# A change to a kernel

A Trainium2 kernel in Tile for eight cores. Each change is traced through the code before it is run; then its result is given, and at the end why.

## The inputs

From the reference program:

~~~python
kernel_name = 'mk_conv_preact_d2_conv_nhwc256_r2_d50e73'
~~~

The reference program's inputs, by name, type and shape, before any split over the cores:

~~~text
x: bfloat16 [32, 56, 56, 128]
L0_conv_qkv_weight: bfloat16 [384, 128]
L0_conv_qkv_bias: bfloat16 [384]
L0_conv_proj_weight: bfloat16 [128, 128]
L0_conv_proj_bias: bfloat16 [128]
L0_conv_rel_pos_table: bfloat16 [169, 8]
L1_conv_w: bfloat16 [3, 3, 128, 128]
L1_conv_pruning_mask: bfloat16 [1152, 128]
~~~

## The kernel

This version passes the check below.

~~~python
import ml_dtypes
import numpy as np
from concourse import bass, mybir
from concourse.libnrt import PhysicalAddress
from concourse.replica_groups import get_dma_mask_from_physical, logical_to_physical_core_id
BF = mybir.dt.bfloat16
F32 = mybir.dt.float32
ACTF = mybir.ActivationFunctionType
ALU = mybir.AluOpType
NI = 4
def input_shard_spec():
    return {"x": (("core_a", "core_b", "hbm"), None, None, None)}
def _consts():
    even = np.zeros((128, 2), np.float32)
    for p in range(128):
        even[p, (p // 16) % 2] = 1.0
    avg = np.zeros((128, 128), np.float32)
    for p in range(128):
        g = p // 4
        avg[p, 4 * g:4 * g + 4] = 0.25
    mask = np.zeros((128, 2, 4, 49), np.float32)
    lab = lambda i, last: (1 if i < 4 else 2) if last else 0
    for var in range(2):
        for pair in range(4):
            for w in range(2):
                wj = 2 * pair + w
                l = np.array([3 * lab(r, var == 1) + lab(c, wj == 7) for r in range(7) for c in range(7)])
                mask[64 * w:64 * w + 49, var, pair, :] = np.where(l[:, None] != l[None, :], -100.0, 0.0)
    ones = np.zeros((128, 2, 32), np.float32)
    ones[:, 0, :16] = 1.0
    ones[:, 1, 16:] = 1.0
    sel = np.zeros((85, 128), np.float32)
    for w in range(2):
        for m in range(49):
            sel[(6 - m // 7) * 13 + 6 - m % 7, 64 * w + m] = 1.0
    return even, avg, mask.reshape(128, -1), ones.reshape(128, -1), sel
def kernel(tc, ins, outs):
    nc = tc.nc
    out = outs[0]
    x = ins["x"]
    V, S, T, G, SP = nc.vector, nc.scalar, nc.tensor, nc.gpsimd, nc.sync
    even, avg_, mask_, ones_, sel_ = _consts()
    cb_d = nc.inline_tensor(np.concatenate([np.eye(128, dtype=np.float32), ones_, mask_], 1).astype(ml_dtypes.bfloat16), name="c_bf")
    cf_d = nc.inline_tensor(np.concatenate([avg_, even], 1).astype(np.float32), name="c_f")
    sel_d = nc.inline_tensor(sel_.astype(ml_dtypes.bfloat16), name="c_sel")
    chunks = [(i, 0, 7) for i in range(NI - 1)] + [(NI - 1, 0, 3), (NI - 1, 3, 5), (NI - 1, 5, 7)]
    land = [nc.dram_tensor(f"land{k}", (8, b1 - b0, 112, 512), BF) for k, (i, b0, b1) in enumerate(chunks)]
    WORD = [7, 0, 1, 2, 3, 4, 5, 6]
    NB = 8 * NI
    from contextlib import ExitStack
    ctx = ExitStack()
    with ctx:
        cst = ctx.enter_context(tc.tile_pool(name="cst", bufs=1))
        wk = ctx.enter_context(tc.tile_pool(name="wk", bufs=2))
        sm = ctx.enter_context(tc.tile_pool(name="sm", bufs=4))
        ps_s = ctx.enter_context(tc.tile_pool(name="ps_s", bufs=2, space=bass.MemoryType.PSUM))
        ps_o = ctx.enter_context(tc.tile_pool(name="ps_o", bufs=1, space=bass.MemoryType.PSUM))
        ps_m = ctx.enter_context(tc.tile_pool(name="ps_m", bufs=2, space=bass.MemoryType.PSUM))
        mm = lambda: ps_m.tile([128, 512], F32, name="mm")
        xT = [cst.tile([128, 3136], BF, name=f"xT{i}") for i in range(NI)]
        NXW = 4
        xw = [cst.tile([128, 8, 64], BF, name=f"xw{i}") for i in range(NXW)]
        x1 = [cst.tile([128, 3136], BF, name=f"x1_{i}") for i in range(NI)]
        xh = [cst.tile([128, 58, 60], BF, name=f"xh{i}") for i in range(2)]
        ob = [cst.tile([112, 7, 512], BF, name=f"ob{i}") for i in range(NI)]
        vE = [cst.tile([128, 4, 4, 32], BF, name=f"vE{i}") for i in range(2)]
        vO = [cst.tile([128, 4, 4, 32], BF, name=f"vO{i}") for i in range(2)]
        cb = cst.tile([128, 128 + 64 + 392], BF, name="cb")
        cf = cst.tile([128, 130], F32, name="cf")
        wT = cst.tile([128, 384], BF, name="wT")
        pT = cst.tile([128, 128], BF, name="pT")
        tabr = cst.tile([85, 85, 8], BF, name="tabr")
        selb = cst.tile([85, 128], BF, name="selb")
        qkvb = cst.tile([128, 3], BF, name="qkvb")
        prb = cst.tile([128, 1], BF, name="prb")
        w_s = cst.tile([128, 9, 128], BF, name="w_s")
        m_s = cst.tile([128, 9, 128], BF, name="m_s")
        kw = cst.tile([128, 9, 128], BF, name="kw")
        epst = cst.tile([128, 1], F32, name="epst")
        onesf = cst.tile([128, 128], F32, name="onesf")
        SP.dma_start_transpose(out=xT[0][:, :], in_=x[0].rearrange("r c h -> (r c) h"))
        S.dma_start(out=cf[:], in_=cf_d[:])
        S.dma_start(out=cb[:], in_=cb_d[:])
        S.dma_start(out=selb[:], in_=sel_d[:])
        tt = ins["L0_conv_rel_pos_table"][:, :]
        S.dma_start(out=tabr[:].rearrange("p k h -> p (k h)"), in_=bass.AP(tensor=tt.tensor, offset=tt.offset, ap=[[8, 85], [1, 680]]))
        S.preload_act_table_set("natural_log_exp_and_others")
        G.dma_start(out=qkvb[:], in_=ins["L0_conv_qkv_bias"].rearrange("(t p) -> p t", p=128))
        G.dma_start(out=prb[:], in_=ins["L0_conv_proj_bias"].rearrange("(p t) -> p t", t=1))
        SP.dma_start_transpose(out=wT[:], in_=ins["L0_conv_qkv_weight"][:, :])
        SP.dma_start_transpose(out=pT[:], in_=ins["L0_conv_proj_weight"][:, :])
        for i in range(1, NI):
            SP.dma_start_transpose(out=xT[i][:, :], in_=x[i].rearrange("r c h -> (r c) h"))
        G.dma_start(out=w_s[:], in_=ins["L1_conv_w"].rearrange("a b i o -> i (a b) o"))
        G.dma_start(out=m_s[:], in_=ins["L1_conv_pruning_mask"].rearrange("(t i) o -> i t o", i=128))
        V.memset(epst[:], 1e-5)
        for t in xw:
            V.memset(t[:], 0.0)
        for t in vE + vO:
            V.memset(t[:], 0.0)
        ident = cb[:, 0:128]
        onesb = cb[:, 128:192].rearrange("p (a b) -> p a b", a=2)
        maskt = cb[:, 192:584].rearrange("p (a b c) -> p a b c", a=2, b=4)
        avg = cf[:, 0:128]
        evm = cf[:, 128:130]
        biasT = cst.tile([128, 2, 4, 4, 2, 49], BF, name="biasT")
        brel = cst.tile([128, 8, 49], BF, name="brel")
        def bias_setup():
            pbias = mm()
            T.matmul(pbias[:, :392].rearrange("p (h r c) -> p h r c", h=8, r=7), selb[:],
                     bass.AP(tensor=tabr[:].tensor, offset=tabr[:].offset, ap=[list(tabr[:].ap[0]), [1, 8], [104, 7], [8, 7]]), start=True, stop=True)
            S.copy(out=brel[:].rearrange("p h n -> p (h n)"), in_=pbias[:, :392])
        def bias_var(var):
            for hp in range(4):
                for par in range(2):
                    V.tensor_tensor(out=biasT[:, var, hp, :, par, :], in0=maskt[:, var],
                                    in1=brel[:, 2 * hp + par, :].unsqueeze(1).to_broadcast([128, 4, 49]), op=ALU.add)
        sc9 = cst.tile([128, 128], F32, name="sc9")
        scb = cst.tile([128, 128], F32, name="scb")
        def conv_w1():
            G.memset(onesf[:], 1.0 / 1152.0)
            for t in xh:
                G.memset(t[:, 0, :], 0.0)
                G.memset(t[:, 57, :], 0.0)
                G.memset(t[:, 1:57, 0:2], 0.0)
                G.memset(t[:, 1:57, 58:60], 0.0)
            V.tensor_reduce(out=sc9[:], in_=w_s[:].rearrange("p t o -> p o t"), axis=mybir.AxisListType.X, op=ALU.add, apply_absolute_value=True)
            S.activation(out=kw[:], in_=w_s[:], func=ACTF.Sign)
        def conv_w2():
            pss = mm()
            T.matmul(pss[:, :128], onesf[:], sc9[:], start=True, stop=True)
            V.tensor_copy(out=scb[:], in_=pss[:, :128])
        def conv_w3():
            V.tensor_tensor(out=kw[:], in0=kw[:], in1=m_s[:], op=ALU.mult)
            V.tensor_tensor(out=kw[:], in0=kw[:], in1=scb[:].unsqueeze(1).to_broadcast([128, 9, 128]), op=ALU.mult)
        stt = {}
        def bn_piece(key, src, k):
            if key not in stt:
                stt[key] = sm.tile([128, 7, 6], F32, name="st" + key[0], tag="st" + key[0])
            V.bn_stats(out=stt[key][:, k, :], in_=src[:, 448 * k:448 * k + 448])
        def bn_fin(key):
            mv = sm.tile([128, 2], F32, name="mv")
            V.bn_aggr(out=mv[:], in_=stt[key][:])
            me = sm.tile([128, 2], F32, name="me")
            V.tensor_copy(out=me[:, 0:1], in_=mv[:, 0:1])
            V.scalar_tensor_tensor(out=me[:, 1:2], in0=mv[:, 0:1], scalar=mv[:, 0:1], in1=mv[:, 1:2], op0=ALU.mult, op1=ALU.add)
            return me
        def gstat(me):
            pg = mm()
            T.matmul(pg[:, 0:2], avg, me[:], start=True, stop=True)
            gm = sm.tile([128, 2], F32, name="gm")
            V.tensor_copy(out=gm[:], in_=pg[:, 0:2])
            nm2 = sm.tile([128, 1], F32, name="nm2")
            V.tensor_scalar(out=nm2[:], in0=gm[:, 0:1], scalar1=gm[:, 0:1], scalar2=-1.0, op0=ALU.mult, op1=ALU.mult)
            V.tensor_scalar(out=nm2[:], in0=nm2[:], scalar1=gm[:, 1:2], scalar2=0.0, op0=ALU.add, op1=ALU.max)
            rs = sm.tile([128, 1], F32, name="rs")
            S.activation(out=rs[:], in_=nm2[:], func=ACTF.Ln, bias=epst[:])
            S.activation(out=rs[:], in_=rs[:], func=ACTF.Exp, scale=-0.5)
            return gm, rs
        def hilo(src, name):
            t = sm.tile([128, 2], BF, name=name)
            V.tensor_copy(out=t[:, 0:1], in_=src)
            V.tensor_tensor(out=t[:, 1:2], in0=src, in1=t[:, 0:1], op=ALU.subtract)
            return t
        prm = {}
        tmp = {}
        def prep_a(i):
            tmp[i] = bn_fin("a%d" % i)
        def prep_b(i):
            gm, rs = gstat(tmp[i])
            wf = cst.tile([128, 384], BF, name=f"wf{i % 2}", tag=f"wf{i % 2}")
            V.tensor_scalar(out=wf[:, 0:128], in0=wT[:, 0:128], scalar1=rs[:], scalar2=0.25, op0=ALU.mult, op1=ALU.mult)
            V.tensor_scalar(out=wf[:, 128:384], in0=wT[:, 128:384], scalar1=rs[:], scalar2=None, op0=ALU.mult)
            tmp[i] = (wf, hilo(gm[:, 0:1], "mh"))
        def prep_c(i):
            wf, mh = tmp[i]
            pq = mm()
            T.matmul(pq[:, 0:2], wf[:, 0:128], mh[:], start=True, stop=True)
            T.matmul(pq[:, 2:4], wf[:, 256:384], mh[:], start=True, stop=True)
            pc = sm.tile([128, 4], F32, name="pc")
            V.tensor_copy(out=pc[:], in_=pq[:, 0:4])
            qb = sm.tile([128, 1], F32, name="qb")
            V.scalar_tensor_tensor(out=qb[:], in0=qkvb[:, 0:1], scalar=0.25, in1=pc[:, 0:1], op0=ALU.mult, op1=ALU.subtract)
            V.tensor_tensor(out=qb[:], in0=qb[:], in1=pc[:, 1:2], op=ALU.subtract)
            qbo = sm.tile([128, 1], F32, name="qbo")
            V.tensor_tensor(out=qbo[:], in0=qb[:], in1=evm[:, 1:2], op=ALU.mult)
            vb = sm.tile([128, 1], F32, name="vb")
            V.scalar_tensor_tensor(out=vb[:], in0=qkvb[:, 2:3], scalar=pc[:, 2:3], in1=pc[:, 3:4], op0=ALU.subtract, op1=ALU.subtract)
            tmp[i] = hilo(vb[:], "vh")
            pb = sm.tile([128, 1], F32, name="pb")
            prm[i] = (wf, qb, qbo, pb)
        def prep_d(i):
            pp = mm()
            T.matmul(pp[:, 0:2], pT[:], tmp[i][:], start=True, stop=True)
            pb = prm[i][3]
            V.tensor_reduce(out=pb[:], in_=pp[:, 0:2], axis=mybir.AxisListType.X, op=ALU.add)
            V.tensor_tensor(out=pb[:], in0=pb[:], in1=prb[:], op=ALU.add)
        qes, kts, ptd, ond = {}, {}, {}, {}
        def xwin(n):
            i, wi = n // 8, WORD[n % 8]
            d = xw[n % NXW][:, :, 0:49].rearrange("p w (r c) -> p w r c", r=7)
            s = xT[i][:].rearrange("p (r c) -> p r c", r=56)
            rows = [(0, 7, 7 * wi + 3)] if wi < 7 else [(0, 4, 52), (4, 7, 0)]
            for r0, r1, a in rows:
                sr = s[:, a:a + r1 - r0]
                G.tensor_copy(out=d[:, 0:7, r0:r1], in_=sr[:, :, 3:52].rearrange("p r (w c) -> p w r c", c=7))
                G.tensor_copy(out=d[:, 7, r0:r1, 0:4], in_=sr[:, :, 52:56])
                G.tensor_copy(out=d[:, 7, r0:r1, 4:7], in_=sr[:, :, 0:3])
        def stage_q(n):
            wf, qb, qbo, pb = prm[n // 8]
            pq = mm()
            T.matmul(pq[:, :392].rearrange("p (w n) -> p w n", w=8), wf[:, 0:128], xw[n % NXW][:, :, 0:49], start=True, stop=True)
            qe = wk.tile([128, 2, 392], BF, name="qe")
            V.tensor_scalar(out=qe[:, 0, :], in0=pq[:, :392], scalar1=qb[:], scalar2=evm[:, 0:1], op0=ALU.add, op1=ALU.mult)
            S.activation(out=qe[:, 1, :], in_=pq[:, :392], func=ACTF.Identity, bias=qbo[:], scale=evm[:, 1:2])
            qes[n] = qe
        def stage_k(n):
            wf = prm[n // 8][0]
            pk = mm()
            T.matmul(pk[:, :392].rearrange("p (w n) -> p w n", w=8), wf[:, 128:256], xw[n % NXW][:, :, 0:49], start=True, stop=True)
            kt = wk.tile([128, 392], BF, name="kt")
            S.copy(out=kt[:], in_=pk[:, :392])
            kts[n] = kt
        def stage_v(n):
            wf = prm[n // 8][0]
            pv = mm()
            for pr in range(4):
                T.matmul(pv[:, pr * 128:(pr + 1) * 128], xw[n % NXW][:, 2 * pr:2 * pr + 2, :].rearrange("p a s -> p (a s)"), wf[:, 256:384], start=True, stop=True)
            ve, vo = vE[n % 2], vO[n % 2]
            pvv = pv[:].rearrange("p (a q d) -> p a q d", q=2, d=16)
            V.tensor_copy(out=ve[:].rearrange("p a h e -> p (a h) e")[:, :, 0:16], in_=pvv[:, :, 0, :])
            V.tensor_copy(out=vo[:].rearrange("p a h e -> p (a h) e")[:, :, 16:32], in_=pvv[:, :, 1, :])
        def stage_s(n, half):
            var = 1 if WORD[n % 8] == 7 else 0
            qe, kt = qes[n], kts[n]
            sp = ps_s.tile([128, 2, 512], F32, name="sp")
            for hh in range(2):
                T.matmul(sp[:113, hh, :392], ident[:113, :113], biasT[:113, var, 2 * half + hh].rearrange("p a b c -> p (a b c)"), start=True, stop=False, skip_group_check=True)
            for pr in range(4):
                for hh in range(2):
                    hp = 2 * half + hh
                    for w in range(2):
                        wn = 2 * pr + w
                        T.matmul(sp[64 * w:64 * w + 49, hh, pr * 98:(pr + 1) * 98].rearrange("p (a n) -> p a n", a=2), kt[32 * hp:32 * hp + 32, wn * 49:wn * 49 + 49],
                                 qe[32 * hp:32 * hp + 32, :, wn * 49:wn * 49 + 49], start=False, stop=(pr == 3), skip_group_check=True)
            pt = wk.tile([128, 2, 4, 2, 49], BF, name="pt", bufs=4)
            S.activation(out=pt[:113].rearrange("p h a b c -> p h (a b c)"), in_=sp[:113, :, :392], func=ACTF.Exp)
            ptd[n, half] = pt
        def stage_o(n):
            ve, vo = vE[n % 2], vO[n % 2]
            od = ps_o.tile([128, 2, 512], F32, name="od")
            for par in range(2):
                for hp in range(4):
                    for w in range(2):
                        T.matmul(od[32 * hp:32 * hp + 32, w, 256:452].rearrange("p (a n) -> p a n", a=4), onesb[64 * w:64 * w + 49, par, :],
                                 ptd[n, hp // 2][64 * w:64 * w + 49, hp % 2, :, par, :], start=(par == 0), stop=(par == 1), skip_group_check=True)
            for pr in range(4):
                for par in range(2):
                    for hp in range(4):
                        for w in range(2):
                            T.matmul(od[32 * hp:32 * hp + 32, w, pr * 49:pr * 49 + 49], (ve, vo)[par][64 * w:64 * w + 49, pr, hp, :],
                                     ptd[n, hp // 2][64 * w:64 * w + 49, hp % 2, pr, par, :], start=(par == 0), stop=(par == 1), skip_group_check=True)
            lt = wk.tile([128, 2, 196], F32, name="lt")
            S.activation(out=lt[:], in_=od[:, :, 256:452], func=ACTF.Ln)
            S.activation(out=lt[:], in_=lt[:], func=ACTF.Exp, scale=-1.0)
            on = wk.tile([128, 8, 49], BF, name="on")
            V.tensor_tensor(out=on[:].rearrange("p (a w) n -> p w a n", w=2), in0=od[:, :, 0:196].rearrange("p w (a n) -> p w a n", a=4),
                            in1=lt[:].rearrange("p w (a n) -> p w a n", a=4), op=ALU.mult)
            ond[n] = on
        def stage_p(n):
            i, wi = n // 8, WORD[n % 8]
            pb = prm[i][3]
            pj = mm()
            pv = pj[:, :392].rearrange("p (r c) -> p r c", r=7)
            ov = ond[n][:].rearrange("p w (r c) -> p w r c", r=7)
            T.matmul(pv[:, :, 3:52].rearrange("p r (w c) -> p r w c", c=7), pT[:], ov[:, 0:7].rearrange("p w r c -> p r w c"), start=True, stop=True)
            T.matmul(pv[:, :, 52:56], pT[:], ov[:, 7, :, 0:4], start=True, stop=True)
            T.matmul(pv[:, :, 0:3], pT[:], ov[:, 7, :, 4:7], start=True, stop=True)
            for r0, r1, d in [(0, 7, 7 * wi + 3)] if wi < 7 else [(0, 4, 52), (4, 7, 0)]:
                sl = slice(56 * d, 56 * (d + r1 - r0))
                V.scalar_tensor_tensor(out=x1[i][:, sl], in0=pj[:, 56 * r0:56 * r1], scalar=pb[:], in1=xT[i][:, sl], op0=ALU.add, op1=ALU.add)
            for k in {1: [0], 2: [1], 3: [2], 5: [3], 6: [4], 7: [5, 6]}.get(n % 8, []):
                bn_piece("b%d" % i, x1[i], k)
        def gn2_a(i):
            tmp["g", i] = bn_fin("b%d" % i)
        def gn2_b(i):
            gm, rs = gstat(tmp["g", i])
            nb = sm.tile([128, 1], F32, name="nb")
            V.tensor_scalar(out=nb[:], in0=gm[:, 0:1], scalar1=rs[:], scalar2=-1.0, op0=ALU.mult, op1=ALU.mult)
            V.tensor_scalar(out=xh[i % 2][:, 1:57, 2:58], in0=x1[i][:].rearrange("p (r c) -> p r c", r=56), scalar1=rs[:], scalar2=nb[:], op0=ALU.mult, op1=ALU.add)
        ys = {}
        def conv1(i, b):
            pc = mm()
            h = xh[i % 2]
            for t in range(9):
                T.matmul(pc[:, :448].rearrange("p (r c) -> p r c", r=8), kw[:, t, :], h[:, 8 * b + t // 3:8 * b + t // 3 + 8, 1 + t % 3:57 + t % 3], start=(t == 0), stop=(t == 8))
            y = wk.tile([128, 448], BF, name="y")
            V.tensor_tensor(out=y[:], in0=pc[:, :448], in1=x1[i][:, 448 * b:448 * b + 448], op=ALU.add)
            ys[i, b] = y
        def conv2(i, b):
            pt_ = ps_m.tile([112, 4, 128], BF, name="mmt", tag="mm")
            for j in range(4):
                T.transpose(out=pt_[:, j, :], in_=ys[i, b][:, j:j + 445:4], identity=ident)
            S.copy(out=ob[i][:, b, :], in_=pt_[:].rearrange("p j c -> p (j c)"))
        with tc.collective(replica_groups=[list(range(8))], shared_outs=[l[:] for l in land], sems=len(chunks)) as cc:
            def send(k):
                i, b0, b1 = chunks[k]
                src = ob[i][:, b0:b1, :]
                ov = lambda img: out[img, 8 * b0:8 * b1].rearrange("r c f -> (r c f)").rearrange("(b p f) -> p b f", p=112, f=512)
                lv = lambda r: land[k][r].rearrange("b p f -> (b p f)")
                for arm in tc.SwitchCoreId([mybir.EngineType.Pool, mybir.EngineType.SP], n=128):
                    rank = arm.logical % 8
                    base = arm.logical - rank
                    dphys = logical_to_physical_core_id(base)
                    dphys = getattr(dphys, "phys", dphys)
                    if rank == 0:
                        cc.wait_entry_barrier(synchronizes=[land[k][:]])
                        SP.dma_start(out=ov(i), in_=src)
                        inc = 0
                        for r in range(1, 8):
                            sp_ = logical_to_physical_core_id(base + r)
                            sp_ = getattr(sp_, "phys", sp_)
                            inc += bin(get_dma_mask_from_physical(sp_, dphys)).count("1")
                        cc.wait_inc(cc.sems[k], inc, acquire=[land[k][:]])
                        for r in range(1, 8):
                            SP.dma_start(out=out[NI * r + i, 8 * b0:8 * b1].rearrange("r c f -> (r c f)"), in_=lv(r))
                    else:
                        pa = PhysicalAddress.from_phys(dphys, node_id=arm.node_id_4)
                        cc.remote_dma(land[k][rank].rearrange("b p f -> p b f"), src, remote_sem=cc.sems[k], pid=pa.pnc, routing_id=pa.rid,
                                      dma_engine_mask=get_dma_mask_from_physical(int(arm) % 128, dphys))
            ck = {(i, b1): k for k, (i, b0, b1) in enumerate(chunks)}
            def conv2_send(i, b):
                conv2(i, b)
                if (i, b + 1) in ck:
                    send(ck[(i, b + 1)])
            early, late = {}, {}
            for i in range(1, NI):
                b = 8 * (i - 1)
                for j in range(4):
                    late.setdefault(b + j, []).append(lambda i=i, j=j: [bn_piece("a%d" % i, xT[i], k) for k in (2 * j, 2 * j + 1) if k < 7])
                late.setdefault(b + 3, []).append(lambda i=i: prep_a(i))
                early.setdefault(b + 4, []).append(lambda i=i: prep_b(i))
                early.setdefault(b + 5, []).append(lambda i=i: prep_c(i))
                early.setdefault(b + 6, []).append(lambda i=i: prep_d(i))
            for i in range(NI - 1):
                late.setdefault(8 * i + 8, []).append(lambda i=i: gn2_a(i))
                early.setdefault(8 * i + 9, []).append(lambda i=i: gn2_b(i))
            late.setdefault(2, []).append(conv_w1)
            late.setdefault(3, []).append(conv_w2)
            late.setdefault(4, []).append(conv_w3)
            late.setdefault(0, []).append(lambda: bias_var(0))
            cv = {8 * i + 10 + b: (i, b) for i in range(NI - 1) for b in range(7)}
            xwin(0)
            xwin(1)
            for k in range(7):
                bn_piece("a0", xT[0], k)
            prep_a(0)
            bias_setup()
            prep_b(0)
            prep_c(0)
            stage_q(0)
            stage_k(0)
            stage_v(0)
            bias_var(1)
            bias_var(0)
            prep_d(0)
            early.pop(0, None)
            late[0] = late[0][:-1]
            for n in range(NB):
                if n + 2 < NB:
                    xwin(n + 2)
                stage_s(n, 0)
                if n + 1 < NB:
                    stage_q(n + 1)
                stage_s(n, 1)
                if n + 1 < NB:
                    stage_k(n + 1)
                for f in early.get(n, []):
                    f()
                if n in cv:
                    conv1(*cv[n])
                if n + 1 < NB:
                    stage_v(n + 1)
                stage_o(n)
                if n in cv:
                    conv2_send(*cv[n])
                if n:
                    stage_p(n - 1)
                for f in late.get(n, []):
                    f()
            stage_p(NB - 1)
            gn2_a(NI - 1)
            conv1(*cv[NB])
            gn2_b(NI - 1)
            conv2_send(*cv[NB])
            conv1(NI - 1, 0)
            for b in range(1, 7):
                conv1(NI - 1, b)
                conv2_send(NI - 1, b - 1)
            conv2_send(NI - 1, 6)
~~~

## The check

Each version is built for the chip and then run in the instruction-level simulator with its race detector on. The run must end, and the outputs must be finite and agree with the reference within bounds. A version can fail by a data race, a semaphore race, a deadlock, NaN or inf, wrong values, a read of memory that it has not written, or a refusal by the build. The simulator fills memory that was never written with NaN and refuses most reads of bytes that still belong to an earlier tile. Tile gives a tile its slot at its first write; tiles of one tag take their slots in the order in which the code first writes them, while other ready work may be reordered; a deadlock over slots is found when the kernel is built.

## Change 1, to the kernel above

~~~diff
--- before.py
+++ after.py
@@ -43,7 +43,7 @@
     cb_d = nc.inline_tensor(np.concatenate([np.eye(128, dtype=np.float32), ones_, mask_], 1).astype(ml_dtypes.bfloat16), name="c_bf")
     cf_d = nc.inline_tensor(np.concatenate([avg_, even], 1).astype(np.float32), name="c_f")
     sel_d = nc.inline_tensor(sel_.astype(ml_dtypes.bfloat16), name="c_sel")
-    chunks = [(i, 0, 7) for i in range(NI - 1)] + [(NI - 1, 0, 3), (NI - 1, 3, 5), (NI - 1, 5, 7)]
+    chunks = [(i, b0, b1) for i in range(2) for b0, b1 in ((0, 4), (4, 7))] + [(2, 0, 3), (2, 3, 5), (2, 5, 7)] + [(3, b, b + 1) for b in range(7)]
     land = [nc.dram_tensor(f"land{k}", (8, b1 - b0, 112, 512), BF) for k, (i, b0, b1) in enumerate(chunks)]
     WORD = [7, 0, 1, 2, 3, 4, 5, 6]
     NB = 8 * NI
@@ -63,8 +63,8 @@
         x1 = [cst.tile([128, 3136], BF, name=f"x1_{i}") for i in range(NI)]
         xh = [cst.tile([128, 58, 60], BF, name=f"xh{i}") for i in range(2)]
         ob = [cst.tile([112, 7, 512], BF, name=f"ob{i}") for i in range(NI)]
-        vE = [cst.tile([128, 4, 4, 32], BF, name=f"vE{i}") for i in range(2)]
-        vO = [cst.tile([128, 4, 4, 32], BF, name=f"vO{i}") for i in range(2)]
+        vE = [cst.tile([128, 4, 4, 32], BF, name=f"vE{i}") for i in range(3)]
+        vO = [cst.tile([128, 4, 4, 32], BF, name=f"vO{i}") for i in range(3)]
         cb = cst.tile([128, 128 + 64 + 392], BF, name="cb")
         cf = cst.tile([128, 130], F32, name="cf")
         wT = cst.tile([128, 384], BF, name="wT")
@@ -115,6 +115,8 @@
                 for par in range(2):
                     V.tensor_tensor(out=biasT[:, var, hp, :, par, :], in0=maskt[:, var],
                                     in1=brel[:, 2 * hp + par, :].unsqueeze(1).to_broadcast([128, 4, 49]), op=ALU.add)
+            bv = biasT[:, var].rearrange("p a b c d -> p (a b c d)")
+            S.activation(out=bv, in_=bv, func=ACTF.Exp)
         sc9 = cst.tile([128, 128], F32, name="sc9")
         scb = cst.tile([128, 128], F32, name="scb")
         def conv_w1():
@@ -226,7 +228,7 @@
             pv = mm()
             for pr in range(4):
                 T.matmul(pv[:, pr * 128:(pr + 1) * 128], xw[n % NXW][:, 2 * pr:2 * pr + 2, :].rearrange("p a s -> p (a s)"), wf[:, 256:384], start=True, stop=True)
-            ve, vo = vE[n % 2], vO[n % 2]
+            ve, vo = vE[n % 3], vO[n % 3]
             pvv = pv[:].rearrange("p (a q d) -> p a q d", q=2, d=16)
             V.tensor_copy(out=ve[:].rearrange("p a h e -> p (a h) e")[:, :, 0:16], in_=pvv[:, :, 0, :])
             V.tensor_copy(out=vo[:].rearrange("p a h e -> p (a h) e")[:, :, 16:32], in_=pvv[:, :, 1, :])
@@ -234,20 +236,21 @@
             var = 1 if WORD[n % 8] == 7 else 0
             qe, kt = qes[n], kts[n]
             sp = ps_s.tile([128, 2, 512], F32, name="sp")
-            for hh in range(2):
-                T.matmul(sp[:113, hh, :392], ident[:113, :113], biasT[:113, var, 2 * half + hh].rearrange("p a b c -> p (a b c)"), start=True, stop=False, skip_group_check=True)
             for pr in range(4):
                 for hh in range(2):
                     hp = 2 * half + hh
                     for w in range(2):
                         wn = 2 * pr + w
                         T.matmul(sp[64 * w:64 * w + 49, hh, pr * 98:(pr + 1) * 98].rearrange("p (a n) -> p a n", a=2), kt[32 * hp:32 * hp + 32, wn * 49:wn * 49 + 49],
-                                 qe[32 * hp:32 * hp + 32, :, wn * 49:wn * 49 + 49], start=False, stop=(pr == 3), skip_group_check=True)
-            pt = wk.tile([128, 2, 4, 2, 49], BF, name="pt", bufs=4)
-            S.activation(out=pt[:113].rearrange("p h a b c -> p h (a b c)"), in_=sp[:113, :, :392], func=ACTF.Exp)
+                                 qe[32 * hp:32 * hp + 32, :, wn * 49:wn * 49 + 49], start=True, stop=True, skip_group_check=True)
+            pe = wk.tile([128, 2, 4, 2, 49], BF, name="pe", bufs=4)
+            S.activation(out=pe[:113].rearrange("p h a b c -> p h (a b c)"), in_=sp[:113, :, :392], func=ACTF.Exp)
+            pt = wk.tile([128, 2, 4, 2, 49], BF, name="pt", bufs=6)
+            G.tensor_tensor(out=pt[:113].rearrange("p h a b c -> p (h a b c)"), in0=pe[:113].rearrange("p h a b c -> p (h a b c)"),
+                            in1=biasT[:113, var, 2 * half:2 * half + 2].rearrange("p h a b c -> p (h a b c)"), op=ALU.mult)
             ptd[n, half] = pt
         def stage_o(n):
-            ve, vo = vE[n % 2], vO[n % 2]
+            ve, vo = vE[n % 3], vO[n % 3]
             od = ps_o.tile([128, 2, 512], F32, name="od")
             for par in range(2):
                 for hp in range(4):
@@ -342,14 +345,14 @@
                 early.setdefault(b + 4, []).append(lambda i=i: prep_b(i))
                 early.setdefault(b + 5, []).append(lambda i=i: prep_c(i))
                 early.setdefault(b + 6, []).append(lambda i=i: prep_d(i))
-            for i in range(NI - 1):
-                late.setdefault(8 * i + 8, []).append(lambda i=i: gn2_a(i))
-                early.setdefault(8 * i + 9, []).append(lambda i=i: gn2_b(i))
+            for i in range(NI):
+                late.setdefault(8 * i + 9, []).append(lambda i=i: gn2_a(i))
+                (early.setdefault(8 * i + 10, []) if i < NI - 1 else late.setdefault(8 * i + 9, [])).append(lambda i=i: gn2_b(i))
             late.setdefault(2, []).append(conv_w1)
             late.setdefault(3, []).append(conv_w2)
             late.setdefault(4, []).append(conv_w3)
             late.setdefault(0, []).append(lambda: bias_var(0))
-            cv = {8 * i + 10 + b: (i, b) for i in range(NI - 1) for b in range(7)}
+            cv = {8 * i + 11 + b: (i, b) for i in range(NI - 1) for b in range(7)}
             xwin(0)
             xwin(1)
             for k in range(7):
@@ -366,35 +369,32 @@
             prep_d(0)
             early.pop(0, None)
             late[0] = late[0][:-1]
-            for n in range(NB):
+            for n in range(NB + 2):
                 if n + 2 < NB:
                     xwin(n + 2)
-                stage_s(n, 0)
+                if n < NB:
+                    stage_s(n, 0)
                 if n + 1 < NB:
                     stage_q(n + 1)
-                stage_s(n, 1)
+                if n < NB:
+                    stage_s(n, 1)
                 if n + 1 < NB:
                     stage_k(n + 1)
                 for f in early.get(n, []):
                     f()
+                if n - 1 in cv:
+                    conv2_send(*cv[n - 1])
                 if n in cv:
                     conv1(*cv[n])
                 if n + 1 < NB:
                     stage_v(n + 1)
-                stage_o(n)
-                if n in cv:
-                    conv2_send(*cv[n])
-                if n:
-                    stage_p(n - 1)
+                if 1 <= n <= NB:
+                    stage_o(n - 1)
+                if n >= 2:
+                    stage_p(n - 2)
                 for f in late.get(n, []):
                     f()
-            stage_p(NB - 1)
-            gn2_a(NI - 1)
-            conv1(*cv[NB])
-            gn2_b(NI - 1)
-            conv2_send(*cv[NB])
-            conv1(NI - 1, 0)
-            for b in range(1, 7):
+            for b in range(7):
                 conv1(NI - 1, b)
-                conv2_send(NI - 1, b - 1)
+                conv2_send(*((NI - 1, b - 1) if b else cv[NB + 1]))
             conv2_send(NI - 1, 6)
~~~

### Trace

1. The hunks in order.
 - `chunks`: 6 entries become 4 + 3 + 7 = 14. This sets the `land` tensors, the `sems=len(chunks)` count and the `ck` keys.
 - `vE`, `vO`: two buffers become three, indexed `n % 3`.
 - `bias_var`: an in-place Exp over `biasT[:, var]` on ScalarE.
 - `stage_s`: the identity-times-bias matmuls into `sp` go away. Score matmuls become `start=True, stop=True`. A new tag `pe` (4 slots) takes the Exp. `pt` (now 6 slots) is the GpSimd product of `pe` and `biasT`.
 - `stage_o`: index `n % 3`.
 - `gn2_a`/`gn2_b` move to 8i+9 and 8i+10, with image 3 at late 33. `cv` moves to 8i+11+b.
 - Main loop: runs to NB + 2 = 34 trips. `stage_o` lags by one, `stage_p` by two, and conv2 by one. The tail is shortened.

2. Chunks. Keys `(i, b1)` are (0,4), (0,7), (1,4), (1,7), (2,3), (2,5), (2,7) and (3,1) to (3,7). `conv2_send(i, b)` sends at `(i, b+1)`, so each of 14 chunks is sent once, if every (i, b) is visited. A chunk's source `ob[i][:, b0:b1, :]` is complete at b = b1-1. Each chunk has its own `cc.sems[k]`, and the awaited `inc` is computed from the same masks. No sem or landing tensor is shared. How many collective sems the builder can grant is not printed.

3. Conv schedule. `cv` keys are 11..17, 19..25 and 27..33. Trip 11 runs `conv1(0,0)`. Trip 12 runs `conv2_send(0,0)`, then `conv1(0,1)`. Trip 18 runs `conv2_send(0,6)`. Trip 33 runs `conv2_send(2,5)` and `conv1(2,6)`. In the tail, b = 0 runs `conv1(3,0)` and then `conv2_send(*cv[33])`, which is (2,6). b = 1..6 sends (3,0)..(3,5), and the last line sends (3,6). Does `y` with 2 slots suffice? At most two are alive, and the older is read before a third is first written. Every pair is visited once, so this closes.

4. Group-norm two. Are all seven `bn_piece("b0", ...)` in before `gn2_a(0)`? `stage_p(7)` runs at trip 9 and issues pieces 5 and 6. `late[9]` follows it. `gn2_b(0)` is in `early[10]`, ahead of `conv1(0,0)` at trip 11. For image 3, `stage_p(31)` runs at trip 33, then `late[33]` holds `gn2_a(3)` followed by `gn2_b(3)`. The tail conv1 reads `xh[1]` afterwards. `gn2_b(2)` at 26 rewrites `xh[0]`, whose last reader is `conv1(0,6)` at 17. This closes.

5. Value buffers. At trip n, `stage_v(n+1)` writes index (n+1)%3 while `stage_o(n-1)` reads (n-1)%3 and n%3 waits its turn. These three are distinct. The memset loop `for t in vE + vO` covers the third pair, so the half of each 32-wide group that the copies skip is zero. `on`: `stage_o(n-1)` writes it beside the live `on` of n-2, which is two of two slots, and `stage_p(n-2)` frees one in the same trip. `pt`: trip n holds (n-1, 0..1) and (n, 0..1), four of six. No slot cycle appears.

6. Bias as a factor. Is the Exp applied twice to any variant? `late[0] = late[0][:-1]` drops the queued `bias_var(0)`, so each variant runs once in the prologue, before `stage_s(0, 0)`. All 128 partitions of `biasT` are written, since `selb` has 128 columns. exp(-100) rounds to about 0, and exp(a)·exp(b) equals the former exponent of the sum. The GpSimd operands `pt`, `pe` and `biasT` are all in SBUF, which is legal; the Trainium skill's PSUM page bars GpSimd only from PSUM.

7. Accumulation flags. With `start=True` on each score matmul, does one clear another's partial sum? Each 98-column block on each w is a single complete matmul with no later addition. By the Trainium skill's PSUM page, `first_mm` clears bits, not data, so finished blocks survive.

8. Rows of `sp`. The removed matmul was `T.matmul(sp[:113, hh, :392], ident[:113, :113], ...)`, with M = 113, and it wrote partitions 0 to 112. What now writes them? The score matmul's output is `sp[64 * w:64 * w + 49, ...]`, with stationary `kt[..., wn*49:wn*49+49]`, so M = 49. For w = 0 that is partitions 0..48, and for w = 1 it is 64..112. Over pr = 0..3 the columns 0..391 of both banks are covered, but only on these rows.

9. Is there any writer of partitions 49..63? Rounding up to the quadrant might seem to help: M = 49 reaches quadrants 0 and 1. The Trainium skill's PSUM page says that on the inactive partitions of a written quadrant the bit is set and the data is untouched, so no data arrives. No memset of `sp` exists. PSUM is fully divided: `ps_s` 2 × 2 banks, `ps_o` 2, `ps_m` 2, total 8. The `ps_s` slots therefore have no other tag writing them.

10. The reader: `S.activation(out=pe[:113]..., in_=sp[:113, :, :392], func=ACTF.Exp)` spans partitions 0..112, including 49..63, 2 × 392 columns each. At trip 0, half 0, this is the first `sp` tile and those 15 rows have never been written. Later tiles have the same hole. The product then carries the values into `pt[49:64]`. Do they reach an output? `stage_o` contracts only `64 * w:64 * w + 49`, so rows 49..63 are dropped and the final numbers would be right. The read itself is still of unwritten bytes, at an unconditional instruction in every trip.

11. Weighing. The schedule shifts, buffer counts, chunk keys and factored bias all close. The fault left is certain on every schedule and early: the first score Exp reads 15 partitions of `sp` that lost their only writer with the identity matmul. The forecast is a refusal for reading unwritten PSUM. The nearest alternative is the same bytes showing as NaN in `pe`. Since they never reach an output, a pass would need the simulator to let the read through.

Verdict before the run: it reads memory that it has not written, or goes out of bounds (chance of passing: 8 in 100).

### Result

The version read memory that it had not written, or went out of bounds.

~~~text
concourse.bass_interp.WorkerFailure: Worker process crashed during simulation: 1 (exit code 1), 2 (exit code 1), 3 (exit code 1), 4 (exit code 1), 5 (exit code 1), 6 (exit code 1), 7 (exit code 1), 8 (exit code 1)
Worker 1 raised RuntimeError: Attempt to read data for psum tensor sp_280 (id: 8) accessed memory that's partially uninitialized
(The other workers' errors are in this exception's `raised`, and on stderr.)
~~~

## Trying a fix

Steps 8 to 10 found this: `sp_280` is the `sp` tile of `stage_s`, partially uninitialized on partitions 49 to 63. The 113-row Exp needs finite data there; letting the w = 0 score matmul produce 64 rows supplies it and leaves both readers whole.

~~~diff
--- before.py
+++ after.py
@@ -242,5 +242,5 @@
                     for w in range(2):
                         wn = 2 * pr + w
-                        T.matmul(sp[64 * w:64 * w + 49, hh, pr * 98:(pr + 1) * 98].rearrange("p (a n) -> p a n", a=2), kt[32 * hp:32 * hp + 32, wn * 49:wn * 49 + 49],
+                        T.matmul(sp[64 * w:64 * w + 64 - 15 * w, hh, pr * 98:(pr + 1) * 98].rearrange("p (a n) -> p a n", a=2), kt[32 * hp:32 * hp + 32, wn * 49:wn * 49 + 64 - 15 * w],
                                  qe[32 * hp:32 * hp + 32, :, wn * 49:wn * 49 + 49], start=True, stop=True, skip_group_check=True)
             pe = wk.tile([128, 2, 4, 2, 49], BF, name="pe", bufs=4)
~~~

For w = 0 the widest `kt` slice ends at 6 * 49 + 64 = 358, inside 392, so rows 0 to 63 receive finite scores in all 392 columns; w = 1 keeps rows 64 to 112. The 15 extra rows are never contracted by `stage_o`. No tile or slot is added. The remaining risk is a fault hidden behind the early crash, in the 14 sends or the rounding of the factored bias. Chance of passing: 87 in 100.

The patched version passed the check.

The run confirms that `sp` is fully written where the Exp reads it; the patched version was not run on a chip. The patch cures the read and gives up no line of the change: rows 49..63 now hold the scores of the queries of window `wn` against the first 15 keys of window `wn + 1`; the Exp and the product read them, but no output uses them. The patch therefore makes the read a read of written bytes and leaves the outputs as they would have been. The refusal is for uninitialized bytes, and `stage_o` drops these rows. Splitting the Exp and the product by `w` would also do.

## Why change 1 failed

The deciding rule is the checker's refusal of unwritten bytes, whether or not an output uses them. Before the change the identity matmul protected the read: `T.matmul(sp[:113, hh, :392], ident[:113, :113], ...)` filled all 113 rows, the gap included, as a side effect of seeding the bias.

On a chip (not run) the stale rows would do no harm: Exp and the product act per partition, and `stage_o` takes only `64 * w:64 * w + 49` of `pt`.

The trace in hindsight. The forecast was right, and steps 8 to 10 decided it. One detail of step 10 is false: the read is not in every trip, since `if n < NB:` guards both calls of `stage_s`, so the Exp runs in trips 0 to 31 of the 34; the forecast does not turn on it. Recounted: 14 chunks, 34 trips, PSUM 4 + 2 + 2 = 8 banks and four of six `pt` slots agree with the code. Step 2 left open how many collective semaphores the builder grants; the failing version got as far as simulation and the patched version passed, with the same 14 chunks, so that doubt is settled. The patched version also keeps the schedule, the three value buffers and the Exp of `biasT` that steps 3 to 6 closed. The message fits step 9's finding that no other writer exists.

To carry over. When a writer of a tile is removed, such as a full-width matmul that seeds an accumulation, list the partitions and columns that the remaining writers cover and compare them with the range that each reader takes, including gaps between sub-blocks such as 49..63.
